# A change to a kernel

A Trainium2 kernel in raw Bass. Each change is traced through the code before it is run; then its result is given, and at the end why.

## The inputs

From the reference program:

~~~python
kernel_name = 'mk_gnn_preln_d2_gnn_r8_f19c20'
~~~

The reference program's inputs, by name, type and shape:

~~~text
x: float32 [6250, 128]
src: int32 [206250]
dst: int32 [206250]
edge_attr_64: float32 [206250, 64]
L0_gnn_W1: float32 [128, 128]
L0_gnn_b1: float32 [128]
L0_gnn_W2: float32 [128, 128]
L0_gnn_b2: float32 [128]
L1_gnn_u: float32 [64, 64]
L1_gnn_w1: float32 [256, 256]
L1_gnn_b1: float32 [256]
L1_gnn_w2: float32 [256, 256]
L1_gnn_b2: float32 [256]
L1_gnn_w3: float32 [256, 128]
L1_gnn_b3: float32 [128]
~~~

## The kernel

This version passes the check below. Parts that the changes do not touch are left out, as marked.

~~~python
import itertools
from contextlib import ExitStack
import concourse.bass as bass
from concourse import mybir
ALU = mybir.AluOpType
ACT = mybir.ActivationFunctionType
AX = mybir.AxisListType
F32 = mybir.dt.float32
F16 = mybir.dt.float16
I32 = mybir.dt.int32
I16 = mybir.dt.int16
P = 128
N, F = 6250, 128
E = 206250
HI = -(-N // P)
NP = HI * P
TAIL = N - (HI - 1) * P
# ... lines 18 to 35 left out
AC = 10
AE = P * AC
AT = -(-E // AE)
OVER = AT * AE - E
AH = AT // 2
AW = 44
AQ = 3
AU = 6
AS = 3
AK = 512 // AH
TURNS = AT // (AQ * AU)
UNITS_A = AU * TURNS
BW = 4
RB = 4
# ... lines 50 to 52 left out
EF = 64
HOT = AQ * AC * AW + EF - AW
EC = E // P
ET = E - P * EC
EDGES = ((P, slice(0, EC)), (ET, slice(EC, EC + 1)))
# ... lines 58 to 67 stand in the diff
TOP = 16384.0
# ... lines 69 to 75 stand in the diff
        def sb(name, shape, dt, ctx=top):
            return ctx.enter_context(nc.sbuf_tensor(name, shape, dt))
        def ps(name, shape, ctx):
            return ctx.enter_context(nc.psum_tensor(name, shape, F32))
        def sem(name, ctx=top):
            return ctx.enter_context(nc.semaphore(name))
# ... lines 82 to 88 left out
        ident = sb("ident", [P, P], F32)
# ... lines 90 to 95 left out
        iota_lo = sb("iota_lo", [P, P], F16)
# ... lines 97 to 99 left out
        W1_sb = sb("W1_sb", [P, F], F32)
# ... lines 101 to 140 left out
        def subtract_codes(pool, ql, fetched, relative, r, i, h):
# ... lines 142 to 147 left out
            nc.gpsimd.tensor_scalar(ql[:, h, :, :, 0], ql[:, h, :, :, 0], float(CLIP), None, ALU.min
# ... lines 149 to 155 left out
        def load_nodes(sp, tile, s):
            sp.dma_start(tile[:, 0:HI - 1, :], x[0:(HI - 1) * P, :].rearrange("(c p) f -> p c f", p=P)).then_inc(s, 16)
# ... lines 158 to 165 stand in the diff
            hi_i = sb("hi_i", [P, EC + 1], I32, pre)
            ql = sb("ql", [P, EC + 1, 2], F32, pre)
        g_all = sb("g_all", [P, HI, 2, F], F16)
# ... lines 169 to 171 left out
        gap = sb("gap", [P, 6 * F], F32, operand_ctx)
        h = sb("h", [P, HI, F], F32, operand_ctx)
# ... lines 174 to 182 stand in the diff
            tiles = sb("tiles", [HI, P], F32, ph)
            qlpad = sb("qlpad", [P, PADC * 2], F32, ph)
# ... lines 185 to 188 left out
            cnt = sb("cnt", [P, HI + 1], F32, ph)
            sign2 = sb("sign2", [P, HI], F32, ph)
            cnt2 = sb("cnt2", [P, HI], F32, ph)
            half = sb("half", [P, 1], F32, ph)
            row_i = sb("row_i", [P, HI], I32, ph)
# ... lines 194 to 207 left out
            square = sb("square", [P, F], F32, ph)
# ... lines 209 to 211 left out
            ones_p = sb("ones_p", [P, 1], F32, ph)
# ... lines 213 to 216 left out
            arel = hot[0:AH, :, :].rearrange("q s n -> q (s n)")[:, 0:2 * AE].rearrange("q (t e) -> q t e", t=2)
            relT = sb("relT", [P, AT, AC], F32, ph)
            iota_w = sb("iota_w", [P, AW], F32, ph)
            base_i = sb("base_i", [1, UNITS_A, BW], I32, ph)
            at_i = sb("at_i", [1, TURNS], I32, ph)
            base_q = sb("base_q", [AH, 2], F32, ph)
            tp = ps("tp1", [P, 2, 512], ph)
            agg_p = ps("agg_p", [P, AS, 512], ph)
            small_p = ps("small_p", [P, 2, 512], ph)
            next_p = small_p[:, 0, 0:HI]
            mx_p = small_p[0:1, 0, 64:64 + HI]
            rank_p = ps("rank_p", [P, 512], ph)
            norm_p, hist_p, order_p = rank_p[:, 0:1], rank_p[:, 64:64 + HI], rank_p[:, 256:256 + HI]
# ... lines 230 to 235 stand in the diff
            s_edges = sem("s_edges", ph)
            s_iota = sem("s_iota", ph)
            s_targets = sem("s_targets", ph)
            s_const = sem("s_const", ph)
# ... lines 240 to 246 stand in the diff
            s_hist_p = sem("s_hist_p", ph)
            s_hist = sem("s_hist", ph)
            s_row_f = sem("s_row_f", ph)
            s_rows_i = sem("s_rows_i", ph)
            s_rows = [sem(f"s_rows{b}", ph) for b in range(HI // SB)]
            s_recounted = sem("s_recounted", ph)
            s_first = sem("s_first", ph)
            s_small_p = sem("s_small_p", ph)
# ... lines 255 to 264 left out
            s_pad = sem("s_pad1", ph)
            s_x = sem("s_x1", ph)
            s_shift = sem("s_shift", ph)
            s_w = sem("s_w1", ph)
            s_adst = sem("s_adst", ph)
            s_base = sem("s_base", ph)
# ... lines 271 to 274 left out
            s_loaded = [sem(f"s_loaded{k}", ph) for k in range(AU)]
# ... lines 276 to 279 left out
            s_square = sem("s_square", ph)
# ... lines 281 to 297 left out
            def _(sp):
                with nc.allow_non_contiguous_dma(reason="one element of each row or tile, once"):
                    sp.dma_start(adst[0:AH - 1, 1, :], dst[AE - OVER:E - AE].rearrange("(q e) -> q e", e=2 * AE)[:, 0:AE]
                                 ).then_inc(s_adst, 16)
                    sp.dma_start(adst[1:AH, 0, :], dst[2 * AE - OVER:E].rearrange("(q e) -> q e", e=2 * AE)[:, 0:AE]
# ... lines 303 to 313 stand in the diff
                            sp.dma_start(to[0:ET, EC:EC + 1], of[P * EC:E].rearrange("(p c) -> p c", c=1)
                                         ).then_inc(s_edges, 16)
                def load_unit(r, i, k):
                    n = i * AU + k if r is None else (r * TURNS + i) * AU + k
                    if k == 0 and r is None:
                        at = max(i * (AU * AQ * AE) - OVER, 0)
                    elif k == 0:
                        at = sp.value_load(at_i[0:1, bass.ds(i, 1)], min_val=0, max_val=E - AE)
                    gate(sp, s_summed, n + 1)
                    for q, m in ((0, 1), (1, AQ - 1)) if k == 0 else ((0, AQ),):
                        first = at if k == 0 and q == 0 else i * (AU * AQ * AE) + ((k * AQ + q) * AE - OVER)
                        sp.dma_start(arows[:, k, q:q + m, :, :].rearrange("p q c f -> p q (c f)"),
                                     attr[bass.ds(first, m * AE), :].rearrange("(q p c) f -> p q (c f)", q=m, p=P)
# ... lines 327 to 338 stand in the diff
                sp.wait_ge(s_const, 4)
                with sp.If(rounds > 1):
                    with sp.Fori(1, rounds) as r:
                        with sp.Fori(0, TURNS) as i:
                            for k in range(AU):
# ... lines 344 to 347 left out
                sp.wait_ge(s_w, 32)
            @block.gpsimd
            def _(pool):
# ... lines 351 to 355 left out
                nc.gpsimd.iota(tgt[:, :], [[P, HI]], base=0, channel_multiplier=1,
                               allow_small_or_imprecise_dtypes=True).then_inc(s_targets, 1)
                nc.gpsimd.iota(at_i[:, :], [[AU * AQ * AE, TURNS]], base=-OVER, channel_multiplier=0,
# ... lines 359 to 362 left out
                               allow_small_or_imprecise_dtypes=True).then_inc(s_const, 1)
                pool.wait_ge(s_const, 1)
# ... lines 365 to 371 stand in the diff
                               allow_small_or_imprecise_dtypes=True)
                nc.gpsimd.iota(pcode[:, :], [[MV * TP, FETCHES]], base=0, channel_multiplier=MV,
# ... lines 374 to 378 left out
                pool.wait_ge(s_rows_i, 1)
                for k in range(HI):
# ... lines 381 to 387 stand in the diff
                                               ).then_inc(s_bound, 1)
                pool.wait_ge(s_dis, 1)
                nc.gpsimd.tensor_scalar(sdis[:, :], dis[:, :], SC1, 0.0, ALU.mult, ALU.add).then_inc(s_sdis, 1)
# ... lines 391 to 396 left out
                for q, (k, n) in enumerate(SPLIT):
# ... lines 398 to 409 left out
            def _(dve):
                ch = Chain(dve, s_dve)
                def make_hot(r, i, k):
                    n = (r * TURNS + i) * AU + k
                    dve.wait_ge(s_summed, n + 4)
                    nc.vector.tensor_tensor(
# ... lines 416 to 418 left out
                        .unsqueeze(2).to_broadcast([P, AQ * AC, AW]), ALU.is_equal).then_inc(s_hot, 1)
                def add_unit(r, i, k):
# ... lines 421 to 424 left out
                    dve.wait_ge(s_summed, n + (AU + 1))
                    for q in range(AQ):
                        dve.wait_ge(s_moved, n * AQ + (q + AS * AQ))
                        nc.vector.tensor_tensor(agg[:, bass.ds(at[q], AW)], agg[:, bass.ds(at[q], AW)],
                                                agg_p[:, k % AS, q * EF:q * EF + AW], ALU.add).then_inc(s_moved, 1)
                nc.vector.memset(h[:, HI - 1, :], 0.0).then_inc(s_pad, 1)
                dve.sem_inc(s_moved, AS * AQ)
                dve.wait_ge(s_iota, 2)
                nc.vector.tensor_scalar(above[:, :], rel[:, :], 0.5, None, ALU.is_ge)
                nc.vector.tensor_scalar(below[:, :], rel[:, :], -1.0, None, ALU.is_equal)
                nc.vector.tensor_scalar(corner[:, :], rel[:, :], float(P - 1), None, ALU.is_equal)
                nc.vector.tensor_scalar(ident[:, :], rel[:, :], 0.0, None, ALU.is_equal).then_inc(s_iota, 1)
                ch.step(nc.vector.memset(inv[:, :], 1.0 / SC1))
                dve.wait_ge(s_adst, 64)
                ch.link(nc.vector.tensor_copy(base_q[:, :], adst[:, :, 0]))
# ... lines 440 to 456 stand in the diff
                dve.wait_ge(s_small_p, 2)
                dve.wait_ge(s_const, 4)
                ch.link(nc.vector.tensor_reduce(mx[:, 1:2], last_p[:, :], AX.X, ALU.max))
                ch.link(nc.vector.tensor_scalar(cap[:, :], cap[:, :], mx[:, 1:2], None, ALU.is_le,
                                                ALU.add, accum_out=rnd[:, :]))
                nc.vector.tensor_copy(rounds_i[:, 1:2], rnd[:, :]).then_inc(s_rounds, 1)
# ... lines 463 to 469 stand in the diff
                for n in range(UNITS_A):
                    if n + 2 < UNITS_A:
                        make_hot(0, (n + 2) // AU, (n + 2) % AU)
                    add_unit(0, n // AU, n % AU)
                    m = n - 2 * AU
                    if m < 0:
                        continue
                    if m == 0:
                        dve.wait_ge(s_x, 80)
                    if m < HI // SB:
                        for k in range(m * SB, (m + 1) * SB):
                            ch.step(nc.vector.bn_stats(stats[:, k, :], h[:, k, :]))
                    elif m == 7:
                        ch.wait()
                        for k in range(HI):
# ... lines 485 to 496 stand in the diff
                        ch.link(nc.vector.tensor_scalar(node_i[:, :, :], node_i[:, :, :], P - 1, None, ALU.bitwise_and))
                        nc.vector.tensor_copy(loops[:, :, :, 1], node_i[:, :, :]).then_inc(s_loops, 1)
# ... lines 499 to 508 stand in the diff
                        ch.wait()
# ... lines 510 to 559 stand in the diff
                        ch_b.link(nc.vector.tensor_tensor(bound[:, :], bound[:, :], b1_sb[:, :], ALU.max))
                        ch_b.link(nc.vector.scalar_tensor_tensor(out=bound[:, :], in0=norm[:, :], scalar=float(F) ** 0.5,
                                                                 in1=bound[:, :], op0=ALU.mult, op1=ALU.add))
                    elif m == 30:
                        dve.wait_ge(s_bound, 4)
                        ch_b.n = 4
                        ch_b.link(nc.vector.tensor_scalar(inv2[:, :], bound[:, :], 1.0 / TOP, 1e-30, ALU.mult, ALU.max))
                        nc.vector.reciprocal(scale2[:, :], inv2[:, :])
                    elif m == 36:
                        rounds = attr_rounds(dve)
                        hold_rounds(dve, "dve", s_most)
                with dve.If(rounds > 1):
                    with dve.Fori(1, rounds) as r:
                        nc.vector.tensor_scalar(iota_w[:, :], iota_w[:, :], float(AW), None, ALU.add).then_inc(s_turn, 1)
# ... lines 574 to 576 left out
                        with dve.Fori(0, TURNS) as i:
                            make_hot(r, i, 0)
                            make_hot(r, i, 1)
                            for k in range(AU):
                                if k + 2 < AU:
                                    make_hot(r, i, k + 2)
                                add_unit(r, i, k)
                dve.wait_ge(s_moved, UNITS_A * AQ + AS * AQ)
            @block.scalar
            def _(act):
                def recount_rows(b):
                    act.wait_ge(s_rows[b], 16 * SB)
                    for k in range(b * SB, (b + 1) * SB):
                        if k >= CR:
                            act.wait_ge(s_recounted, k - CR + 1)
# ... lines 592 to 606 stand in the diff
                for f, (t, c, n) in enumerate(AFILL):
                    act.wait_ge(s_aturned, f + 1)
# ... lines 609 to 629 stand in the diff
                        ins = nc.scalar.activation(h[:, c, :], h[:, c, :], ACT.Relu, bias=shift[:, c:c + 1],
                                                   scale=rstd[:, c:c + 1])
                    ins.then_inc(s_h, 1)
                    if i % 4 == 0:
                        c = max(k - 3 * TB, 0)
# ... lines 635 to 641 stand in the diff
                        act.wait_ge(s_pads, 2)
# ... lines 643 to 645 left out
                        with nc.allow_non_contiguous_dma(reason="the last edges, one per partition"):
                            act.dma_start(ql_d[P * EC:E, :].rearrange("(p c) t -> p (c t)", c=1),
                                          ql[0:ET, EC, :]).then_inc(s_stored, 16)
                        act.dma_start(ql_d[E:EP, :].rearrange("(p c) t -> p (c t)", p=P), qlpad[:, :]
                                      ).then_inc(s_stored, 16)
                def scale(q):
# ... lines 652 to 654 left out
                    for c in range(n):
                        ins = nc.scalar.activation(scaled[:, q % 2, c, :], h[:, k + c, :], ACT.Identity,
                                                   scale=sdis[:, k + c:k + c + 1])
                    ins.then_inc(s_scaled, 1)
                    act.wait_ge(s_scaled, q + 1)
                    nc.scalar.copy(g_hi[:, k:k + n, :], scaled[:, q % 2, 0:n, :]).then_inc(s_hi, 1)
# ... lines 661 to 667 left out
            def _(pe):
                pe.sem_inc(s_summed, AU)
# ... lines 670 to 682 left out
                for f, (t, c, n) in enumerate(AFILL):
# ... lines 684 to 686 left out
                    for k in range(n):
                        ins = nc.tensor.transpose(tp[:, f % 2, k * AH:(k + 1) * AH],
                                                  arel[:, t, :].rearrange("q (p c) -> q c p", c=AC)[:, c + k, :],
# ... lines 690 to 696 stand in the diff
                    ins = nc.tensor.matmul(hist_p[:, :], heads_lo[:, t, :], heads_hi[:, t, :],
                                           start=(t == 0), stop=(t == RT - 1))
# ... lines 699 to 702 left out
                nc.tensor.matmul(order_p[:, :], above[:, :], hist[:, :], start=True, stop=False)
                nc.tensor.matmul(order_p[:, :], tiles[:, :], above[0:HI, 0:HI], start=False, stop=True
                                 ).then_inc(s_hist_p, 1)
# ... lines 706 to 733 stand in the diff
                                            ).then_inc(s_small_p, 1)
                hold_rounds(pe, "pe", s_most)
                with pe.If(rounds > 1):
                    with pe.Fori(1, rounds) as r:
                        with pe.Fori(0, TURNS) as i:
                            for k in range(AU):
# ... lines 740 to 795 left out
        with ExitStack() as ph:
# ... lines 797 to 808 left out
            s_w = sem("s_w2", ph)
# ... lines 810 to 814 left out
            s_pad = sem("s_pad2", ph)
# ... lines 816 to 866 left out
            class Rounds:
# ... lines 868 to 952 left out
                def scalar(self, act, rounds):
                    def take_codes(r, b):
                        gate(act, self.turned, r * NB + b + 3)
                        gate(act, self.hot_ready, (r * NB + b) * (BG * GU) + 1)
                        nc.scalar.copy(
                            code[:, bass.ds(b % 2, 1), :, :, :].rearrange("p a t w d -> p (a t w) d"),
                            code_p[:, :, :, :].rearrange("p t k w -> p (t k w)").unsqueeze(2)
                            .to_broadcast([P, 2 * BP, 2])).then_inc(self.codes_ready, 1)
# ... lines 961 to 1037 left out
            def _(sp):
                def load_weights():
                    sp.dma_start(W_sb[:, :], W2).then_inc(s_w, 16)
                    sp.dma_start(w1a[:, :], w1[0:F, :]).then_inc(s_w, 16)
                    for t in range(2):
                        sp.dma_start(w1b[t * EF:(t + 1) * EF, :], w1[F:KU, :]).then_inc(s_w, 16)
                    sp.dma_start(w1u[:, :], w1[KU:KU + EF, :]).then_inc(s_w, 16)
                    sp.dma_start(w2_sb[:, :, :], w2.rearrange("(m p) n -> p m n", p=P)).then_inc(s_w, 16)
                    sp.dma_start(w3_sb[:, :, :], w3.rearrange("(m p) n -> p m n", p=P)).then_inc(s_w, 16)
                    sp.dma_start(dis_g[:, :], dis_d.rearrange("(g p) -> g p", p=GP)).then_inc(s_w, 16)
                    with nc.allow_non_contiguous_dma(reason="vectors, one element per partition"):
                        sp.dma_start(u_sb[:, :], u[0:1, :].rearrange("a n -> n a")).then_inc(s_w, 16)
                        sp.dma_start(c1_sb[:, :], c1.rearrange("(m p) -> p m", p=P)).then_inc(s_w, 16)
                        sp.dma_start(b2_row[:, :], b2.rearrange("(a n) -> a n", a=1).to_broadcast([P, F])
                                     ).then_inc(s_w, 16)
                        sp.dma_start(c3_sb[:, :], c3.rearrange("(p a) -> p a", a=1)).then_inc(s_vec, 16)
                        sp.dma_start(c2_sb[:, :], c2.rearrange("(m p) -> p m", p=P)).then_inc(s_vec, 16)
                def load_x(e):
# ... lines 1056 to 1060 left out
                    if n < GN4:
                        sp.wait_ge(s_pad, 1)
# ... lines 1063 to 1085 left out
                sp.dma_start(b1_row[:, :], b1.rearrange("(a n) -> a n", a=1).to_broadcast([P, F])).then_inc(s_row, 16)
# ... lines 1087 to 1115 left out
            def _(pool):
                def add_half(e):
                    h = e % 2
                    pool.wait_ge(small_ready[h], 32 * (e // 2 + 1) + (16 if h else 0))
                    nc.gpsimd.tensor_scalar(out=h0[:, h, :, :], in0=h0[:, h, :, :], scalar1=0.5, scalar2=0.0,
                                            op0=ALU.mult, op1=ALU.add).then_inc(h_halved, 1)
# ... lines 1122 to 1186 left out
            def _(dve):
                def vectors():
                    nc.vector.tensor_scalar(scale_own[:, :], dis[:, :], inv[:, 0:1], None, ALU.mult).then_inc(s_ident, 1)
                    nc.vector.tensor_scalar(scale_next[:, :], dis[:, :], scale2[:, 0:1], None, ALU.mult
                                            ).then_inc(s_ident, 1)
                def small_vectors():
                    dve.wait_ge(s_small, 1)
                    dve.wait_ge(s_w, 16 * W_LOADS)
                    nc.vector.tensor_tensor(c1_sb[:, :], c1_sb[:, :], lin_p[:, 0, 0:M1], ALU.add).then_inc(s_c1, 1)
                    nc.vector.tensor_scalar(scale_out[0:GP, :], lin_p[0:GP, 1, 0:NB * 4], inv2[0:GP, 0:1], 0.5,
                                            ALU.mult, ALU.mult).then_inc(s_c1, 1)
                    nc.vector.tensor_scalar(b2_row[:, :], b2_row[:, :], 0.5, None, ALU.mult).then_inc(s_c1, 1)
# ... lines 1199 to 1215 left out
                def join(e):
                    b, h = TURN[e], e % 2
                    dve.wait_ge(across_ready[h], 32 * (e // 2 + 1))
                    nc.vector.tensor_tensor(agg[:, b * BN:(b + 1) * BN], agg[:, b * BN:(b + 1) * BN],
                                            across[:, h, :], ALU.add).then_inc(joined, 1)
                def finish_halves(e, h):
# ... lines 1222 to 1231 left out
                    for i, (ks, cols) in enumerate(HALVES):
                        dve.wait_ge(y_done, e + i + 1)
                        of = slice(ks[0], ks[-1] + 1)
                        nc.vector.tensor_tensor(xt[0:GP, h, of, :], xt[0:GP, h, of, :], ylast_p[i], ALU.add
                                                ).then_inc(y_added, 1)
                def finish(e):
# ... lines 1238 to 1247 left out
                    for k in range(GN4):
                        ins = nc.vector.scalar_tensor_tensor(
                            out=hl[0:GP, k, :], in0=lin_p[0:GP, k, :], scalar=scale_out[0:GP, b * 4 + k:b * 4 + k + 1],
                            in1=b2_row[0:GP, :], op0=ALU.mult, op1=ALU.add).then_inc(t_ready, 1)
# ... lines 1252 to 1290 left out
                nc.vector.memset(xt[:, 1, GN4 - 1, :], 0.0).then_inc(s_pad, 1)
                nc.vector.tensor_copy(ident16[:, :], ident[:, :]).then_inc(s_ident, 1)
# ... lines 1293 to 1342 left out
            def _(act):
                def take_codes(b):
# ... lines 1345 to 1347 left out
                    nc.scalar.copy(
                        code[:, b % 2, :, :, :].rearrange("p t w d -> p (t w) d"),
                        code_p[:, :, :, :].rearrange("p t k w -> p (t k w)").unsqueeze(2)
                        .to_broadcast([P, 2 * BP, 2])).then_inc(codes_ready, 1)
                def take_block(b):
                    act.wait_ge(dense_done, b + 1)
                    nc.scalar.copy(total[:, b * BN:(b + 1) * BN], dense_p[:, b % 2, 0:BN]).then_inc(taken, 1)
                def high(t):
# ... lines 1356 to 1358 left out
                    for k in range(n):
                        ins = nc.scalar.activation(uv[:, t % 2, k, :], uv[:, t % 2, k, :], ACT.Relu,
                                                   scale=scale_next[:, c + k:c + k + 1])
                    ins.then_inc(v_ready, 1)
                    act.wait_ge(v_ready, t + 1)
                    nc.scalar.copy(g2[:, c:c + n, 0, :], uv[:, t % 2, 0:n, :]).then_inc(hi_ready, 1)
                def keep_own(sums, n):
                    for i, (k, m) in enumerate(BATCH):
                        act.wait_ge(own_done, n * len(BATCH) + i + 1)
                        nc.scalar.copy(sums[:, k * P:(k + m) * P], dense_p[:, i % 2, 0:m * P]).then_inc(own_kept, 1)
                def take(e):
# ... lines 1370 to 1372 left out
                    nc.scalar.copy(tot[:, e % 2, :], dense_p[:, e % 2, 0:BN]).then_inc(tot_ready, 1)
                def finish_halves(e, h):
                    for ks, cols in HALVES:
                        for k in ks:
                            ins = nc.scalar.activation(hl[0:GP, k, :], xt[0:GP, h, k, :], ACT.Relu,
                                                       bias=shift[0:GP, k:k + 1], scale=rstd[0:GP, k:k + 1])
                        ins.then_inc(hl_ready, 1)
                    for z, bias, zp_done, z_ready in ((z1, c1_sb, z1p_done, z1_ready),
                                                      (z2, c2_sb, z2p_done, z2_ready)):
                        for i, (ks, cols) in enumerate(HALVES):
                            for q in range(M1):
                                act.wait_ge(zp_done, (e + i) * M1 + (q + 1))
                                nc.scalar.activation(z[:, q, cols], win_p[:, i * M1 + q, 0:BN // 2], ACT.Identity,
                                                     bias=bias[:, q:q + 1]).then_inc(z_ready, 1)
# ... lines 1387 to 1390 left out
                def finish(e):
# ... lines 1392 to 1398 left out
                    for k in range(GN4):
                        ins = nc.scalar.activation(hl[0:GP, k, :], xt[0:GP, h, k, :], ACT.Relu,
                                                   bias=shift[0:GP, k:k + 1], scale=rstd[0:GP, k:k + 1])
                    ins.then_inc(hl_ready, 1)
                    for z, bias, zp_done, z_ready in ((z1, c1_sb, z1p_done, z1_ready),
                                                      (z2, c2_sb, z2p_done, z2_ready)):
                        for q in range(M1):
                            act.wait_ge(zp_done, e * M1 + (q + 1))
                            nc.scalar.activation(z[:, q, :], zz_p[:, q, :], ACT.Identity,
                                                 bias=bias[:, q:q + 1]).then_inc(z_ready, 1)
                    act.wait_ge(yT_done, e + 1)
                    nc.scalar.activation(yT[:, :], yT_p[:, :], ACT.Identity, bias=c3_sb[:, 0:1]).then_inc(yT_ready, 1)
# ... lines 1411 to 1454 left out
            def _(pe):
# ... lines 1456 to 1496 left out
                def small_products():
                    pe.wait_ge(s_w, 16 * W_LOADS)
# ... lines 1499 to 1512 left out
                def stages(e, sums):
                    b, h = TURN[e], e % 2
                    def linear():
# ... lines 1516 to 1521 left out
                        for k in range(GN4):
                            of = (tot[:, h, k * GP:(k + 1) * GP] if sums is None
# ... lines 1524 to 1526 left out
                    def attributes():
# ... lines 1528 to 1530 left out
                        for q in range(M1):
                            rows = slice(q * EF, (q + 1) * EF)
# ... lines 1533 to 1569 left out
                def last_stages(sums):
# ... lines 1571 to 1576 left out
                    for i, (ks, cols) in enumerate(HALVES):
                        at = slice(b * BN + cols.start, b * BN + cols.stop)
                        for q in range(M1):
                            rows = slice(q * EF, (q + 1) * EF)
# ... lines 1581 to 1695 left out
~~~

## The check

Each version is built for the chip and then run in the instruction-level simulator with its race detector on. The run must end, and the outputs must be finite and agree with the reference within bounds. A version can fail by a data race, a semaphore race, a deadlock, NaN or inf, wrong values, a read of memory that it has not written, or a refusal by the build. The simulator fills memory that was never written with NaN and refuses most reads of bytes that still belong to an earlier tile.

## Change 1, to the kernel above

~~~diff
--- before.py
+++ after.py
@@ -58,10 +58,11 @@
 PADC = 2
 EP = E + P * PADC
 SB = 7
-SR = 150
-NSR = E // SR
-RT = 11
-RP = NSR // RT
+SR = 160
+RA = AE // SR
+RT = 2 * RA
+SKIP = -(-OVER // SR)
+LEAD = SKIP * SR - OVER
 FAR = 1e6
 CLIP = 1000
 SC1 = 4096.0
@@ -69,7 +70,7 @@
 EPS = 1e-5
 ROUNDS = -(-E // P) + 1
 AROUNDS = -(-NP // AW)
-assert RP * RT * SR == E and RP <= P
+assert RA * SR == AE and SKIP < RA and 0 < LEAD < SR
 assert OVER % AC == 0 and 0 < OVER < AE and TURNS * AQ * AU == AT and AU % AS == 0
 def build(nc, x, src, dst, attr, W1, b1, W2, b2, u, w1, c1, w2, c2, w3, c3, out):
     with ExitStack() as top:
@@ -158,8 +159,7 @@
             sp.dma_start(tile[0:TAIL, HI - 1, :], x[(HI - 1) * P:N, :]).then_inc(s, 16)
         with ExitStack() as pre:
             adst = sb("adst", [AH, 2, AE], I32, pre)
-            heads_i = sb("heads_i", [RP, RT], I32, pre)
-            heads_d = sb("heads_d", [RP, 2, RT], I32, pre)
+            heads_d = sb("heads_d", [AH, 2, 2, RA], I32, pre)
         with ExitStack() as pre:
             src_i = sb("src_i", [P, EC + 1], I32, pre)
             dst_i = sb("dst_i", [P, EC + 1], I32, pre)
@@ -174,9 +174,9 @@
         with ExitStack() as ph:
             rows = sb("rows", [P, RB * SB, SR], I32, ph)
             again = sb("again", [P, CR, SR], F16, ph)
-            heads_f = sb("heads_f", [RP, 2, RT], F16, ph)
-            heads_lo = sb("heads_lo", [RP, RT, P], F16, ph)
-            heads_hi = sb("heads_hi", [RP, RT, HI], F16, ph)
+            heads_f = sb("heads_f", [AH, 2, RT], F16, ph)
+            heads_lo = sb("heads_lo", [AH, RT, P], F16, ph)
+            heads_hi = sb("heads_hi", [AH, RT, HI], F16, ph)
             above = sb("above", [P, P], F32, ph)
             ones_sq = sb("ones_sq", [P, P], F32, ph)
             hist = sb("hist", [P, HI], F32, ph)
@@ -230,6 +230,7 @@
             tiles_p = rank_p[0:HI, 128:128 + P]
             last_p = small_p[0:1, 0, 256:256 + AT]
             firstT_p, nextT_p, disT_p = (small_p[0:HI, 1, k * P:(k + 1) * P] for k in range(3))
+            base_p = small_p[0:1, 1, 0:AT]
             start_p = small_p[0:TP, 1, 3 * P:3 * P + FETCHES]
             s_h = sem("s_h1", ph)
             s_h_d = sem("s_h_d", ph)
@@ -240,7 +241,6 @@
             s_codes = sem("s_codes", ph)
             s_pads = sem("s_pads", ph)
             s_stored = sem("s_stored", ph)
-            s_heads = sem("s_heads", ph)
             s_halfway = sem("s_halfway", ph)
             s_digits = sem("s_digits", ph)
             s_heads_hot = sem("s_heads_hot", ph)
@@ -303,11 +303,9 @@
                                  ).then_inc(s_adst, 16)
                     sp.dma_start(adst[0:1, 0, :], dst[0:AE].rearrange("(q e) -> q e", q=1)).then_inc(s_adst, 16)
                     sp.dma_start(adst[AH - 1:AH, 1, :], dst[E - AE:E].rearrange("(q e) -> q e", q=1)).then_inc(s_adst, 16)
-                def load_nodes_part(a, b):
-                    sp.dma_start(h[:, a:b, :], x[a * P:b * P, :].rearrange("(c p) f -> p c f", p=P)).then_inc(s_x, 16)
                 def load_edges():
                     sp.wait_ge(s_arel, 2)
-                    sp.wait_ge(s_digits, 3)
+                    sp.wait_ge(s_digits, 5)
                     for to, of in ((dst_i, dst), (src_i, src)):
                         sp.dma_start(to[:, 0:EC], of[0:P * EC].rearrange("(p c) -> p c", p=P)).then_inc(s_edges, 16)
                         with nc.allow_non_contiguous_dma(reason="the last edges, one per partition"):
@@ -327,12 +325,7 @@
                                      ).then_inc(s_loaded[k], 16)
                 for n in range(UNITS_A):
                     load_unit(None, n // AU, n % AU)
-                    if n == AU - 1:
-                        for b in range(4):
-                            load_nodes_part(b * 12, b * 12 + 12)
-                        sp.wait_ge(s_pad, 1)
-                        sp.dma_start(h[0:TAIL, HI - 1, :], x[(HI - 1) * P:N, :]).then_inc(s_x, 16)
-                    elif n == AU + 2:
+                    if n == AU + 2:
                         load_edges()
                     elif n == AU + 10:
                         rounds = attr_rounds(sp)
@@ -365,7 +358,7 @@
                 nc.gpsimd.memset(at_i[:, 0:1], 0).then_inc(s_const, 1)
                 nc.gpsimd.memset(agg[:, :], 0.0).then_inc(s_const, 1)
                 nc.gpsimd.memset(cnt[:, HI:HI + 1], float(E)).then_inc(s_targets, 1)
-                nc.gpsimd.memset(half[:, :], -1.0).then_inc(s_targets, 1)
+                nc.gpsimd.memset(half[:, :], float(LEAD - SR)).then_inc(s_targets, 1)
                 nc.gpsimd.memset(qlpad[:, 0:PADC * 2:2], FAR).then_inc(s_pads, 1)
                 nc.gpsimd.memset(qlpad[:, 1:PADC * 2:2], 0.0).then_inc(s_pads, 1)
                 nc.gpsimd.iota(iota_mv[:, :], [[1, HI], [HI, PN]], base=0, channel_multiplier=0,
@@ -381,7 +374,7 @@
                     if k % SB == 0 and k >= RB * SB:
                         pool.wait_ge(s_recounted, k - (RB - 1) * SB)
                     nc.gpsimd.indirect_dma_start(
-                        out=rows[:, k % (RB * SB), :], out_offset=None, in_=dst.rearrange("(r c) -> r c", c=SR),
+                        out=rows[:, k % (RB * SB), :], out_offset=None, in_=dst.rearrange("(r c) -> r c", c=1),
                         in_offset=bass.IndirectOffsetOnAxis(ap=row_i[:, k:k + 1], axis=0)).then_inc(s_rows[k // SB], 16)
                 pool.wait_ge(s_bound, 3)
                 nc.gpsimd.partition_all_reduce(bound[:, :], bound[:, :], P, bass.bass_isa.ReduceOp.max
@@ -440,17 +433,19 @@
                 for t in range(2):
                     nc.vector.tensor_scalar(arel[:, t, :], adst[:, t, :], base_q[:, t:t + 1], None, ALU.subtract
                                             ).then_inc(s_arel, 1)
-                dve.wait_ge(s_heads, 16)
-                nc.vector.tensor_scalar(heads_d[:, 0, :], heads_i[:, :], P.bit_length() - 1, None,
-                                        ALU.logical_shift_right).then_inc(s_digits, 1)
-                nc.vector.tensor_scalar(heads_d[:, 1, :], heads_i[:, :], P - 1, None, ALU.bitwise_and
-                                        ).then_inc(s_digits, 1)
-                dve.wait_ge(s_digits, 2)
-                nc.vector.tensor_copy(heads_f[:, :, :], heads_d[:, :, :]).then_inc(s_digits, 1)
-                dve.wait_ge(s_digits, 3)
+                for d, (op, n) in enumerate(((ALU.logical_shift_right, P.bit_length() - 1), (ALU.bitwise_and, P - 1))):
+                    nc.vector.tensor_scalar(heads_d[:, d, :, :], adst[:, :, 0:AE:SR], n, None, op).then_inc(s_digits, 1)
+                    nc.vector.tensor_scalar(heads_d[0:1, d, 0, SKIP:RA], adst[0:1, 0, LEAD:AE - OVER:SR], n, None, op
+                                            ).then_inc(s_digits, 1)
+                dve.wait_ge(s_digits, 4)
+                nc.vector.tensor_copy(heads_f[:, :, :], heads_d[:, :, :, :].rearrange("p d t k -> p d (t k)")
+                                      ).then_inc(s_digits, 1)
+                dve.wait_ge(s_digits, 5)
+                nc.vector.memset(heads_f[0:1, 0, 0:SKIP], float(HI)).then_inc(s_digits, 1)
+                dve.wait_ge(s_digits, 6)
                 for d, (hot_d, n) in enumerate(((heads_hi, HI), (heads_lo, P))):
-                    nc.vector.tensor_tensor(hot_d[:, :, :], iota_lo[0:RP, 0:n].unsqueeze(1).to_broadcast([RP, RT, n]),
-                                            heads_f[:, d, :].unsqueeze(2).to_broadcast([RP, RT, n]), ALU.is_equal
+                    nc.vector.tensor_tensor(hot_d[:, :, :], iota_lo[0:AH, 0:n].unsqueeze(1).to_broadcast([AH, RT, n]),
+                                            heads_f[:, d, :].unsqueeze(2).to_broadcast([AH, RT, n]), ALU.is_equal
                                             ).then_inc(s_heads_hot, 1)
                 dve.wait_ge(s_targets, 3)
                 nc.vector.tensor_scalar(tgt[:, :], tgt[:, :], -0.5, None, ALU.add).then_inc(s_halfway, 1)
@@ -463,7 +458,7 @@
                 dve.wait_ge(s_akept, len(AFILL))
                 ch.link(nc.vector.memset(relT[0:OVER // AC, 1, :], FAR))
                 ch.link(nc.vector.memset(hot[:, :, AQ * AC * AW:HOT], 0.0))
-                dve.wait_ge(s_base, 64)
+                dve.wait_ge(s_base, 6)
                 make_hot(0, 0, 0)
                 make_hot(0, 0, 1)
                 dve.wait_ge(s_const, 5)
@@ -485,12 +480,15 @@
                             ch.step(nc.vector.bn_aggr(mean_var[:, k, :], stats[:, k, :]))
                         ch.wait()
                         nc.vector.tensor_scalar(var[:, :], mean_var[:, :, 1], EPS, None, ALU.add).then_inc(s_var, 1)
-                    elif m == 19:
+                        dve.wait_ge(s_w, 32)
+                        nc.vector.tensor_tensor(square[:, :], W1_sb[:, :], W1_sb[:, :], ALU.mult).then_inc(s_square, 1)
+                        nc.vector.memset(ones_p[:, :], 1.0).then_inc(s_square, 1)
+                    elif m == 10:
                         dve.wait_ge(s_root, 1)
                         inverse_root(ch, rstd[:, :], root[:, :], var[:, :], tmp[:, :])
                         nc.vector.scalar_tensor_tensor(out=shift[:, :], in0=mean_var[:, :, 0], scalar=-1.0,
                                                        in1=rstd[:, :], op0=ALU.mult, op1=ALU.mult).then_inc(s_shift, 1)
-                    elif m == 9:
+                    elif m == 11:
                         dve.wait_ge(s_node, 2)
                         ch.step(nc.vector.tensor_scalar(hi_n[:, :, :], node_i[:, :, :], P.bit_length() - 1, None,
                                                         ALU.logical_shift_right))
@@ -499,10 +497,6 @@
                         nc.vector.tensor_tensor(loops[:, :, :, 0], turn_n[:, :, :], hi_n[:, :, :], ALU.add
                                                 ).then_inc(s_loops, 1)
                     elif m == 8:
-                        dve.wait_ge(s_w, 32)
-                        nc.vector.tensor_tensor(square[:, :], W1_sb[:, :], W1_sb[:, :], ALU.mult).then_inc(s_square, 1)
-                        nc.vector.memset(ones_p[:, :], 1.0).then_inc(s_square, 1)
-                    elif m == 10:
                         dve.wait_ge(s_edges, 64)
                         for n, c in EDGES:
                             ch.step(nc.vector.tensor_scalar(hi_i[0:n, c], src_i[0:n, c], 7, None, ALU.logical_shift_right))
@@ -510,50 +504,49 @@
                         for n, c in EDGES:
                             ch.step(nc.vector.tensor_scalar(src_i[0:n, c], src_i[0:n, c], P - 1, None, ALU.bitwise_and))
                         ch.wait()
-                    elif m == 11:
+                    elif m == 9:
                         for n, c in EDGES:
                             ch.step(nc.vector.tensor_copy(ql[0:n, c, 1], src_i[0:n, c]))
                             nc.vector.scalar_tensor_tensor(out=ql[0:n, c, 0], in0=dst_i[0:n, c], scalar=float(HI),
                                                            in1=hi_i[0:n, c], op0=ALU.mult, op1=ALU.add
                                                            ).then_inc(s_codes, 1)
                         ch.wait()
-                    elif m == 20:
+                    elif m == 17:
                         dve.wait_ge(s_recounted, HI)
                         ch.link(nc.vector.tensor_scalar(cnt2[:, :], sign2[:, :], 0.5, SR / 2.0, ALU.mult, ALU.add))
-                        nc.vector.scalar_tensor_tensor(out=cnt[:, 0:HI], in0=cnt[:, 0:HI], scalar=float(SR),
-                                                       in1=cnt2[:, :], op0=ALU.mult, op1=ALU.add).then_inc(s_first, 1)
-                    elif m == 22:
+                        nc.vector.tensor_tensor(cnt[:, 0:HI], cnt[:, 0:HI], cnt2[:, :], ALU.add).then_inc(s_first, 1)
+                    elif m == 19:
                         dve.wait_ge(s_small_p, 4)
                         nc.vector.tensor_copy(next_sb[:, :], next_p[:, :]).then_inc(s_next, 1)
                         dve.wait_ge(s_next, 1)
                         ch.link(nc.vector.tensor_tensor(deg[:, :], next_sb[:, :], cnt[:, 0:HI], ALU.subtract))
                         nc.vector.tensor_scalar(deg[:, :], deg[:, :], 1.0, 1.0, ALU.add, ALU.max).then_inc(s_var, 1)
-                    elif m == 23:
+                    elif m == 20:
                         dve.wait_ge(s_var, 2)
                         dve.wait_ge(s_root, 2)
                         inverse_root(ch, dis[:, :], droot[:, :], deg[:, :], dtmp[:, :])
                         dve.sem_inc(s_dis, 1)
-                    elif m == 24:
+                    elif m == 21:
                         dve.wait_ge(s_small_p, 6)
                         nc.vector.tensor_copy(firstT[:, :], firstT_p[:, :]).then_inc(s_firstT, 1)
                         dve.wait_ge(s_firstT, 1)
                         ch.link(nc.vector.tensor_tensor(pairT[:, :], nextT_p[:, PN - 1:P:PN], firstT[:, 0:P:PN],
                                                         ALU.subtract))
                         nc.vector.tensor_reduce(mxT[:, :], pairT[:, :], AX.X, ALU.max).then_inc(s_mxT, 1)
-                    elif m == 26:
+                    elif m == 23:
                         dve.wait_ge(s_small_p, 7)
                         nc.vector.tensor_copy(disT[:, :], disT_p[:, :]).then_inc(s_disT, 1)
-                    elif m == 27:
+                    elif m == 24:
                         dve.wait_ge(s_small_p, 8)
                         ch.link(nc.vector.tensor_reduce(mx[:, 0:1], mx_p[:, :], AX.X, ALU.max))
                         ch.link(nc.vector.tensor_scalar(mx[:, 0:1], mx[:, 0:1], float(P - 1 + PN), None, ALU.add))
                         ch.link(nc.vector.tensor_copy(most_i[:, :], mx[:, 0:1]))
                         nc.vector.tensor_scalar(rounds_i[:, 0:1], most_i[:, :], P.bit_length() - 1, None,
                                                 ALU.logical_shift_right).then_inc(s_most, 1)
-                    elif m == 29:
+                    elif m == 28:
                         dve.wait_ge(s_small_p, 9)
                         nc.vector.tensor_copy(pstart[:, :], start_p[:, :]).then_inc(s_pstart, 1)
-                    elif m == 21:
+                    elif m == 12:
                         dve.wait_ge(s_norm, 1)
                         ch_b = Chain(dve, s_bound)
                         ch_b.link(nc.vector.tensor_scalar(bound[:, :], b1_sb[:, :], -1.0, None, ALU.mult))
@@ -592,15 +585,6 @@
                         nc.scalar.activation(again[:, k % CR, :], rows[:, k % (RB * SB), :], ACT.Sign,
                                              bias=tgt[:, k:k + 1], scale=-1.0, accum_out=sign2[:, k:k + 1]
                                              ).then_inc(s_recounted, 1)
-                with nc.allow_non_contiguous_dma(reason="one element of each row or tile, once"):
-                    act.dma_start(heads_i[:, :], dst.rearrange("(p t c) -> p t c", t=RT, c=SR)[:, :, 0]
-                                  ).then_inc(s_heads, 16)
-                    for q in range(AQ):
-                        u = int(q == 0)
-                        act.dma_start(base_i[:, u:UNITS_A, q],
-                                      dst[(u * AQ + q) * AE - OVER:E:AQ * AE].rearrange("(a t) -> a t", a=1)
-                                      ).then_inc(s_base, 16)
-                    act.dma_start(base_i[:, 0, 0:1], dst[0:1].rearrange("(a e) -> a e", a=1)).then_inc(s_base, 16)
                 act.dma_start(W1_sb[:, :], W1).then_inc(s_w, 16)
                 with nc.allow_non_contiguous_dma(reason="a bias, one element per partition"):
                     act.dma_start(b1_sb[:, :], b1.rearrange("(p a) -> p a", a=1)).then_inc(s_w, 16)
@@ -609,21 +593,34 @@
                     nc.scalar.copy(relT[:, t:AT:2, c:c + n].rearrange("p q c -> p c q"),
                                    tp[:, f % 2, 0:n * AH].rearrange("p (c q) -> p c q", q=AH)
                                    ).then_inc(s_akept, 1)
+                act.wait_ge(s_small_p, 2)
+                for t in range(2):
+                    for k in range(AQ):
+                        u, q = divmod(2 * k + t, AQ)
+                        nc.scalar.copy(base_i[:, u::2, q], base_p[:, t * AH + k:(t + 1) * AH:AQ]).then_inc(s_base, 1)
                 act.wait_ge(s_hist_p, 1)
                 nc.scalar.copy(hist[:, :], hist_p[:, :]).then_inc(s_hist, 1)
                 act.wait_ge(s_hist_p, 2)
                 nc.scalar.copy(tiles[:, :], tiles_p[:, :]).then_inc(s_hist, 1)
                 act.wait_ge(s_hist_p, 3)
                 act.wait_ge(s_targets, 3)
-                nc.scalar.activation(row_i[:, :], order_p[:, :], ACT.Relu, bias=half[:, :]).then_inc(s_rows_i, 1)
-                nc.scalar.activation(cnt[:, 0:HI], order_p[:, :], ACT.Relu, bias=half[:, :]).then_inc(s_row_f, 1)
+                nc.scalar.activation(row_i[:, :], order_p[:, :], ACT.Relu, bias=half[:, :], scale=float(SR)
+                                     ).then_inc(s_rows_i, 1)
+                nc.scalar.activation(cnt[:, 0:HI], order_p[:, :], ACT.Relu, bias=half[:, :], scale=float(SR)
+                                     ).then_inc(s_row_f, 1)
+                for c in range(0, HI - 1, 12):
+                    act.dma_start(h[:, c:c + 12, :], x[c * P:(c + 12) * P, :].rearrange("(c p) f -> p c f", p=P)
+                                  ).then_inc(s_x, 16)
+                act.wait_ge(s_pad, 1)
+                act.dma_start(h[0:TAIL, HI - 1, :], x[(HI - 1) * P:N, :]).then_inc(s_x, 16)
                 act.wait_ge(s_halfway, 1)
-                for b in range(HI // SB):
+                for b in range(HI // SB - 2):
                     recount_rows(b)
                 act.wait_ge(s_var, 1)
                 nc.scalar.activation(root[:, :], var[:, :], ACT.Sqrt).then_inc(s_root, 1)
                 act.wait_ge(s_norm_p, 1)
                 nc.scalar.activation(norm[:, :], norm_p[:, :], ACT.Sqrt).then_inc(s_norm, 1)
+                recount_rows(HI // SB - 2)
                 act.wait_ge(s_shift, 1)
                 for i, (k, n) in enumerate(BATCH):
                     for c in range(k, k + n):
@@ -635,7 +632,9 @@
                         act.wait_ge(s_h, i + 1)
                         act.dma_start(h_d[c * P:(k + n) * P, :].rearrange("(c p) f -> p c f", p=P), h[:, c:k + n, :]
                                       ).then_inc(s_h_d, 16)
-                    if i == 4:
+                    if i == 3:
+                        recount_rows(HI // SB - 1)
+                    if i == 9:
                         act.wait_ge(s_var, 2)
                         nc.scalar.activation(droot[:, :], deg[:, :], ACT.Sqrt).then_inc(s_root, 1)
                     if i == 2:
@@ -690,7 +689,8 @@
                                                   ident[0:AH, 0:AH])
                     ins.then_inc(s_aturned, 1)
                 for t in range(2):
-                    nc.tensor.transpose(last_p[:, t * AH:(t + 1) * AH], arel[:, t, AE - 1:AE], ident[0:AH, 0:AH]
+                    nc.tensor.transpose(last_p[:, t * AH:(t + 1) * AH], arel[:, t, AE - 1:AE], ident[0:AH, 0:AH])
+                    nc.tensor.transpose(base_p[:, t * AH:(t + 1) * AH], base_q[:, t:t + 1], ident[0:AH, 0:AH]
                                         ).then_inc(s_small_p, 1)
                 pe.wait_ge(s_heads_hot, 2)
                 for t in range(RT):
@@ -706,28 +706,28 @@
                 for n in range(UNITS_A):
                     sum_unit(0, n // AU, n % AU)
                     m = n - 2 * AU
-                    if m == 9:
+                    if m == 8:
                         pe.wait_ge(s_square, 2)
                         pe.wait_ge(s_row_f, 1)
                         nc.tensor.matmul(norm_p[:, :], square[:, :], ones_p[:, :], start=True, stop=True
                                          ).then_inc(s_norm_p, 1)
                     elif m == 10:
                         rounds = attr_rounds(pe)
-                    elif m == 21:
+                    elif m == 18:
                         pe.wait_ge(s_first, 1)
                         nc.tensor.matmul(next_p[:, :], below[:, :], cnt[:, 0:HI], start=True, stop=False)
                         nc.tensor.matmul(next_p[:, :], corner[:, :], cnt[:, 1:HI + 1], start=False, stop=True
                                          ).then_inc(s_small_p, 2)
                         nc.tensor.transpose(firstT_p[:, :], cnt[:, 0:HI], ident[:, :]).then_inc(s_small_p, 1)
-                    elif m == 23:
+                    elif m == 20:
                         pe.wait_ge(s_next, 1)
                         nc.tensor.transpose(nextT_p[:, :], next_sb[:, :], ident[:, :]).then_inc(s_small_p, 1)
-                    elif m == 25:
+                    elif m == 22:
                         pe.wait_ge(s_dis, 1)
                         pe.wait_ge(s_mxT, 1)
                         nc.tensor.transpose(disT_p[:, :], dis[:, :], ident[:, :]).then_inc(s_small_p, 1)
                         nc.tensor.transpose(mx_p[:, :], mxT[:, :], ident[0:HI, 0:HI]).then_inc(s_small_p, 1)
-                    elif m == 28:
+                    elif m == 27:
                         pe.wait_ge(s_startT, 16)
                         pe.wait_ge(s_disT, 1)
                         nc.tensor.transpose(start_p[:, :], startT[:, 0:TP * PN:PN], ident[0:FETCHES, 0:FETCHES]
~~~

### Trace

1. The diff in order.
- Constants: SR=160, RA, RT, SKIP and LEAD replace SR=150, NSR, RT=11 and RP.
- `heads_i` goes. `heads_d` becomes [AH,2,2,RA]; `heads_f`, `heads_lo` and `heads_hi` take AH partitions and RT=16.
- `base_p` is a new view of `small_p` bank 1; `s_heads` goes.
- The SP x loads leave, and `load_edges` waits `s_digits` 5.
- Pool: `half` is LEAD-SR, and the gather reads `dst` with c=1.
- DVE: heads digits come from `adst`; `s_base` is awaited at 6; the m slots are renumbered.
- ACT: two groups of DMAs go. It fills `base_i` from PSUM, scales `order_p` by SR, loads x, splits the recounts and moves `droot` to i=9.
- PE: `base_p` transposes are added, and m slots are renumbered.

2. Constants. AE=1280, AT=162, OVER=207360-206250=1110, AH=81. RA=8, RT=16, SKIP=7, LEAD=1120-1110=10. The assert holds: 8*160=1280, 7<8, 0<10<160.

3. Are the heads at the right places? Tile j≥1 starts at 1280j-1110, so its head k is at 160(8j+k-7)+10. Tile 0 holds `dst[0:1280]` instead. Its slot k=7 is rewritten from `adst[0:1, 0, LEAD:AE - OVER:SR]`, indices 10:170:160, one element, into `SKIP:RA` = 7:8, one element. Slots 0 to 6 get digit 49 in `heads_f`, which no column 0..48 matches. That leaves 1289 heads at 10+160i, the last at 206090, and 206090+160=206250=E. The placement is right.

4. Row starts. With c heads below the target, ACT gives relu(160c-150). For c=0 that is 0; for c=1, 10; for c=1289, 206090. A read of 160 elements ends at E at the latest. `cnt2` is sign2/2+80, the elements below the target, and `cnt + cnt2` is the first edge. At a pad node, 206090+160=206250. The arithmetic is exact in fp32. The gather takes 160 elements per index from a one-column view; whether the builder sizes each run by `out` is not shown by a printed line, so no fault is charged there.

5. `base_i`. `base_p[t*81+q']` is the base of tile 2q'+t. For t=0,k=0: tile 0, u=0,q=0, with 27 entries to `u::2`, also 27 of 54. For t=1,k=2: tile 5, u=1,q=2, 27 entries. Six copies meet `wait_ge(s_base, 6)`. Tile 0's base is `adst[0,0,0]`=dst[0], as the removed DMA gave.

6. PSUM order of `base_p`. PE increments `s_small_p` after each base transpose, and MATMULs complete in program order, so 2 covers all four. ACT then reads bank 1 while DVE reads `last_p` in bank 0. Does PE rewrite bank 1 too early? `firstT_p` waits `s_first`, which DVE raises after `s_base` 6. Ordered.

7. Now the digit writes on DVE. For d=0: `nc.vector.tensor_scalar(heads_d[:, d, :, :], adst[:, :, 0:AE:SR], n, None, op).then_inc(s_digits, 1)` writes all of heads_d[0:81,0,0:2,0:8]. The very next instruction is `nc.vector.tensor_scalar(heads_d[0:1, d, 0, SKIP:RA], ...)`, which writes heads_d[0,0,0,7] again. The same four bytes are written twice. Is there a wait between? None; the first wait is `dve.wait_ge(s_digits, 4)`, after both pairs. For d=1 the same at heads_d[0,1,0,7].

8. Does the engine's own queue order these writes? The Trainium skill's VectorE page says that its DRAIN is a start-to-start gap and no data-visibility fence, and that a stale same-engine read was measured without a semaphore. It does not state that two overlapping writes are ordered for the detector. The printed code treats such pairs as needing a wait:
- `again` on ACT, in the printed lines only a dump, is rewritten after `act.wait_ge(s_recounted, k - CR + 1)`, ACT's own increments.
- `at_i[:, 0:1]` is rewritten on Pool after `pool.wait_ge(s_const, 1)`.
- In this very hunk the memset over `heads_f[0:1, 0, 0:SKIP]` comes after `dve.wait_ge(s_digits, 5)`, the copy's own increment.

Here `heads_d` lacks that line, so a detector that follows semaphores finds two unordered writes of one location, on every schedule. In value the later write would normally land last.

9. The other reads in that chain: `heads_f` copy waits 4, memset waits 5, hot compares wait 6, counts 4+1+1=6. `load_edges` overwrites `adst` and `heads_d` (the second `pre` context reuses the space) after `s_digits` 5, when the copy has finished, and after `s_arel` 2. Both readers are covered.

10. x loads. Ranges c=0,12,24,36 make four DMAs of 16, and the tail after `s_pad` makes 80, matching `dve.wait_ge(s_x, 80)`. They follow `s_hist_p` 3, which needs no x data, so no cycle forms.

11. Slots and waits by hand.
- DVE m=7 raises `s_var` 1, then waits `s_w` 32 (early ACT DMAs), then gives `s_square` 2. PE m=8 uses it.
- ACT recounts batches 0..4, gives root, waits norm_p from PE m=8, recounts 5, then waits `s_shift`. DVE m=10 needs only root. No cycle.
- Pool at k=42 waits `s_recounted` 21, supplied by batches 0..2.
- Batch 6 is recounted at i=3; DVE m=17 waits 49, PE m=18 `s_first`, DVE m=19 `s_small_p` 4, then `s_var` 2 lets ACT i=9 give root 2 for m=20. `BATCH` has at least 13 entries, since 49 nodes go at most 4 at a time into one bank.
- PE m=20 uses `s_next` (m=19), DVE m=21 gives `mxT`, PE m=22 feeds m=23 and m=24.
- `s_norm` at m=12 comes from ACT before the batches; `b1_sb` is covered by `s_w` 32 at m=7.

Each wait has a supplier earlier in the pipeline.

12. Space. `rows` grows by 1120 B, `heads_lo` by 1280, `heads_hi` by 490 per partition; the total cannot be formed from the printed lines.

13. Weighing. Values, counts and slot order hold. The one defect is the unguarded second write of `heads_d[0,d,0,7]`, present on every schedule and early in the run. The detector is expected to report it as a data race, unless it takes one engine's write pairs as ordered, which the waits on `again` and `heads_f` speak against.

Verdict before the run: it fails with a data race (chance of passing: 36 in 100).

### Result

The version failed with a data race.

~~~text
RaceCondition: Single-core race (core 0)
WRITE(heads_d) without proper synchronization with prior op WRITE(heads_d) which is DVE instruction #10, but this WRITE is only synchronized with DVE instructions through #7.
Prior Instruction I-627 : DVE TensorScalarPtr out=[dt.int32@heads_d_set:[[32, 81], [1, 16]]] in=[dt.int32@adst_set:[[2560, 81], [160, 16]], 7] op0=AluOpType.logical_shift_right reverse0=False op1=AluOpType.bypass reverse1=False apply_transpose=False is_tensor_scalar_addr=False is_scalar_tensor_tensor=False is_tensor_tensor_scan=False negate_second_output=False  update:S[s_digits]++1
Current Instruction I-628 : DVE TensorScalarPtr out=[dt.int32@heads_d_set+7:[[32, 1], [1, 1]]] in=[dt.int32@adst_set+10:[[2560, 1], [160, 1]], 7] op0=AluOpType.logical_shift_right reverse0=False op1=AluOpType.bypass reverse1=False apply_transpose=False is_tensor_scalar_addr=False is_scalar_tensor_tensor=False is_tensor_tensor_scan=False negate_second_output=False  update:S[s_digits]++1
~~~

## Trying a fix

Steps 7 and 8 found this fault. I-627 writes `heads_d` for d=0; I-628 rewrites offset 7, partition 0, synchronized only through DVE #7, not #10. The d=1 pair repeats the slip. Each rewrite must wait on its full write's increment: `s_digits` 1, then 3.

~~~diff
--- before.py
+++ after.py
@@ -436,4 +436,5 @@
                 for d, (op, n) in enumerate(((ALU.logical_shift_right, P.bit_length() - 1), (ALU.bitwise_and, P - 1))):
                     nc.vector.tensor_scalar(heads_d[:, d, :, :], adst[:, :, 0:AE:SR], n, None, op).then_inc(s_digits, 1)
+                    dve.wait_ge(s_digits, 2 * d + 1)
                     nc.vector.tensor_scalar(heads_d[0:1, d, 0, SKIP:RA], adst[0:1, 0, LEAD:AE - OVER:SR], n, None, op
                                             ).then_inc(s_digits, 1)
~~~

The wait for `2 * d + 1` counts the full write just issued, and no later increment can fill it, so both pairs become ordered. The total stays 6 and no wait depends on a later instruction. The risk is a second fault that the early race hid: the one-column gather into `rows`, or a wait among the renumbered slots that rests on left-out lines. Chance of passing: 69 in 100.

The patched version passed the check.

The run confirms that both pairs in `heads_d` are now ordered for the detector, and that no second fault shows in the simulator; the patched version was not run on a chip. The patch cures the fault. The d=1 whole write also stands behind the d=0 wait, which it does not need. Nothing else of the change is lost. The pass does not test either of the two waits alone.

## Why change 1 failed

The deciding rule comes from the message: for the detector, program order on the Vector engine does not order two overlapping writes; a wait or an explicit drain must. Before the change the two digit writes filled separate halves of `heads_d`, so neither needed a wait on the other.

Whether a chip would be harmed is unclear: the VectorE page's measured cases are stale reads, not two writes. If the second write did not land last, slot 7 would hold the digits of `adst[0,0,1120]` instead of `adst[0,0,10]`.

The trace in hindsight. Step 7 decided it and step 8 supplied the reason; both hold.

Two places, among others, rest on left-out lines. Step 8 takes `pool.wait_ge(s_const, 1)` to cover the iota into `at_i`, though part of that code is not printed. Step 11 says "`BATCH` has at least 13 entries", which is a guess, since `BATCH` is not printed; its "49 nodes" should read 49 tiles of up to 128 nodes, a slip that leaves the count unchanged.

The result settles step 13's doubt about write pairs of one engine. The patched version keeps the rest of the change, so its pass also answers, in the simulator, the builder's run length in step 4 and the space left open in step 12. The trace named no second fault, and none showed.

To carry over. When a change fills a whole tile and then patches one element from the same engine (Vector, ACT or Pool), check that an explicit drain stands between the two writes or that a wait between them covers the fill's completion, by the fill's own increment or by one ordered after it; a wait after both does not order them.
